# A change to a kernel

A Trainium2 kernel in raw Bass. Each change is traced through the code before it is run; then its result is given, and at the end why.

## The inputs

From the reference program:

~~~python
kernel_name = 'mk_seq_preln_d1_jaxref_r4_96f8ed'
_drawn_inputs = setup_inputs
def setup_inputs(seed: int=0):
    np.random.seed(seed)
    _w = jnp.asarray
    def _L0_attn_setup():
        import jax, jax.numpy as jnp
        import numpy as np
        B, T, D = (2, 512, 256)
        H = 16
        HD = D // H
        WINDOW = 128
        N_GLOBAL = 1
        SCALE = 1.0 / np.sqrt(HD)
        def _attend_mask(T):
            idx = jnp.arange(T)
            dist = jnp.abs(idx[:, None] - idx[None, :])
            attend = dist <= WINDOW
            glb = idx < N_GLOBAL
            attend = attend | glb[:, None] | glb[None, :]
            return attend
        key = jax.random.key(seed)
        ks = jax.random.split(key, 5)
        scale_w = 1.0 / np.sqrt(D)
        return {'x': jax.random.normal(ks[0], (B, T, D), dtype=jnp.float32), 'Wq': jax.random.normal(ks[1], (D, D), dtype=jnp.float32) * scale_w, 'Wk': jax.random.normal(ks[2], (D, D), dtype=jnp.float32) * scale_w, 'Wv': jax.random.normal(ks[3], (D, D), dtype=jnp.float32) * scale_w, 'Wo': jax.random.normal(ks[4], (D, D), dtype=jnp.float32) * scale_w}
    _L0_attn_in = _L0_attn_setup()
    def _L0_ffn_setup():
        import jax, jax.numpy as jnp
        import numpy as np
        def _bitlinear(x, w_latent):
            scale = jax.lax.stop_gradient(jnp.clip(jnp.mean(jnp.abs(w_latent), axis=1, keepdims=True), 1e-05, None))
            tern = jnp.clip(jnp.round(w_latent / scale), -1.0, 1.0)
            w = w_latent + jax.lax.stop_gradient(tern - w_latent)
            return x @ (w * scale).T
        key = jax.random.key(seed)
        ks = jax.random.split(key, 6)
        dim, hidden, rank = (256, 1024, 16)
        B, S = (4, 1024)
        x = jax.random.normal(ks[0], (B, S, dim), dtype=jnp.float32)
        w_fc = 0.02 * jax.random.normal(ks[1], (hidden, dim), dtype=jnp.float32)
        w_proj = 0.02 * jax.random.normal(ks[2], (dim, hidden), dtype=jnp.float32)
        u = 0.02 * jax.random.normal(ks[3], (hidden, rank), dtype=jnp.float32)
        v = 0.02 * jax.random.normal(ks[4], (rank, dim), dtype=jnp.float32)
        fast_b = jax.random.normal(ks[5], (rank, rank), dtype=jnp.float32)
        gate = jnp.float32(0.05)
        return {'x': x, 'fast_b': fast_b, 'w_fc': w_fc, 'w_proj': w_proj, 'u': u, 'v': v, 'gate': gate}
    _L0_ffn_in = _L0_ffn_setup()
    _d = {'L0_attn_x': _L0_attn_in['x'], 'L0_attn_Wq': _L0_attn_in['Wq'], 'L0_attn_Wk': _L0_attn_in['Wk'], 'L0_attn_Wv': _L0_attn_in['Wv'], 'L0_attn_Wo': _L0_attn_in['Wo'], 'L0_ffn_fast_b': _L0_ffn_in['fast_b'], 'L0_ffn_w_fc': _L0_ffn_in['w_fc'], 'L0_ffn_w_proj': _L0_ffn_in['w_proj'], 'L0_ffn_u': _L0_ffn_in['u'], 'L0_ffn_v': _L0_ffn_in['v'], 'L0_ffn_gate': _L0_ffn_in['gate']}
    _x0 = _d['L0_attn_x']
    _d['L0_attn_x'] = jax.random.normal(jax.random.fold_in(jax.random.key(seed), 1), (4, 2048, 256), dtype=_x0.dtype)
    del _x0
    return _d
def setup_inputs(seed=0):
    import zlib
    import numpy as np
    out = dict(_drawn_inputs(seed))
    spreads = {}
    factors = {'L0_ffn_fast_b': 8.0, 'L0_ffn_u': 8.0, 'L0_ffn_v': 8.0}
    for name, (base, spread) in spreads.items():
        noise = np.random.default_rng([zlib.crc32(name.encode()), seed]).standard_normal(out[name].shape)
        drawn = base * np.exp(spread * noise) if base else spread * noise
        out[name] = jnp.asarray(drawn.astype(out[name].dtype))
    for name, factor in factors.items():
        out[name] = (out[name] * factor).astype(out[name].dtype)
    return out
~~~

## The kernel

This version passes the check below. Parts that the changes do not touch are left out, as marked.

~~~python
from contextlib import ExitStack
import numpy as np
import concourse.bass as bass
from concourse import mybir
ACT = mybir.ActivationFunctionType
ALU = mybir.AluOpType
AX = mybir.AxisListType
F32 = mybir.dt.float32
F32R = mybir.dt.float32r
BF16 = mybir.dt.bfloat16
P = 128
B, T, D = 4, 2048, 256
H, HD = 16, 16
# ... lines 14 to 17 left out
KT = D // P
GT = 512
TB = GT // P
G = N // GT
GB = T // GT
VW = HD + 1
VROW = H * VW
# ... lines 25 to 28 left out
DMA = 16
# ... lines 30 to 36 left out
NQ = 4
# ... lines 38 to 45 left out
KROW = T // P * KPITCH
WINDOW = 3 * KPITCH
class Group:
    def __init__(self, g):
        self.g, self.par, self.half = g, g % 2, g // 2
        self.ring, self.turn = g % 4, g // 4
        self.batch, self.of_batch = g // GB, g % GB
# ... lines 53 to 58 left out
def step(body, i):
    body(lambda lag: Group(i - lag) if 0 <= i - lag < G else None)
def identity(pool, tile, sem):
    pool.memset(tile, 1.0).then_inc(sem, 1)
    pool.wait_ge(sem, 1)
    pool.affine_select(out=tile, in_=tile, compare_op=ALU.is_equal, fill=0.0, base=0,
                       pattern=[[-1, P]], channel_multiplier=1).then_inc(sem, 1)
class Norm:
    def __init__(self, nc, ctx, name, outer=None, powers=0):
# ... lines 68 to 81 left out
        self.s_step, self.s_sd, self.s_back, self.s_shift, self.s_scaled, self.s_power = (
            (outer or ctx).enter_context(nc.semaphore(f"{name}_{n}")) for n in ("step", "sd", "back", "shift", "scaled", "power"))
# ... lines 84 to 93 left out
    def spread(self, v, q):
        par, base = q.par, q.g * 3
        v.wait_ge(self.s_step, base + 1)
# ... lines 97 to 99 left out
        v.wait_ge(self.s_step, base + 2)
# ... lines 101 to 104 left out
    def rstd(self, v, q):
        par, base = q.par, q.g * 5
        v.wait_ge(self.s_sd, q.g + 1 - self.powers)
        v.reciprocal(self.r0[:], self.sd[:, par, :]).then_inc(self.s_back, 1)
        v.wait_ge(self.s_back, base + 1)
        v.tensor_tensor(self.t0[:], self.ve[:, par, :], self.r0[:], ALU.mult).then_inc(self.s_back, 1)
        v.wait_ge(self.s_back, base + 2)
        v.tensor_tensor(self.t0[:], self.t0[:], self.r0[:], ALU.mult).then_inc(self.s_back, 1)
        v.wait_ge(self.s_back, base + 3)
        v.tensor_scalar(self.t0[:], self.t0[:], -0.5, 1.5, ALU.mult, ALU.add).then_inc(self.s_back, 1)
        v.wait_ge(self.s_back, base + 4)
# ... lines 116 to 121 left out
    def rstd_power(self, v, q):
        ve = self.ve[:, q.par, :]
        for step, out in enumerate((self.r0[:], self.rs[:, q.par])):
            v.wait_ge(self.s_power, 4 * step + 2)
            v.tensor_tensor(self.t0[:], ve, self.r0[:], ALU.mult).then_inc(self.s_power, 1)
            v.wait_ge(self.s_power, 4 * step + 3)
            v.tensor_tensor(self.t0[:], self.t0[:], self.r0[:], ALU.mult).then_inc(self.s_power, 1)
            v.wait_ge(self.s_power, 4 * step + 4)
            v.tensor_scalar(self.t0[:], self.t0[:], -0.5, 1.5, ALU.mult, ALU.add).then_inc(self.s_power, 1)
            v.wait_ge(self.s_power, 4 * step + 5)
# ... lines 132 to 140 left out
    def root_eps(self, a, q):
        a.wait_ge(self.s_step, q.g * 3 + 3)
        a.activation(self.sd[:, q.par, :], self.mv[:, q.par, :, 1], ACT.Sqrt, bias=self.eps[:, 0:1]
                     ).then_inc(self.s_sd, 1)
    def factor_begin(self, v, q):
        base = q.g * 3
        v.wait_ge(self.s_sd, q.g + 1)
        v.reciprocal(self.r0[:], self.sd[:, q.par, :]).then_inc(self.s_back, 1)
        v.wait_ge(self.s_back, base + 1)
        v.scalar_tensor_tensor(out=self.t0[:], in0=self.mv[:, q.par, :, 1], scalar=EPS, in1=self.r0[:],
                               op0=ALU.add, op1=ALU.mult).then_inc(self.s_back, 1)
    def factor_end(self, v, q):
        base = q.g * 3
        v.wait_ge(self.s_back, base + 2)
        v.scalar_tensor_tensor(out=self.t0[:], in0=self.t0[:], scalar=-0.5, in1=self.r0[:],
                               op0=ALU.mult, op1=ALU.mult).then_inc(self.s_back, 1)
        v.wait_ge(self.s_back, base + 3)
        v.scalar_tensor_tensor(out=self.rs[:, q.par], in0=self.t0[:], scalar=1.5, in1=self.r0[:],
                               op0=ALU.add, op1=ALU.mult).then_inc(self.s_shift, 1)
        v.wait_ge(self.s_shift, q.g * 2 + 1)
        v.scalar_tensor_tensor(out=self.shift[:, q.par], in0=self.mv[:, q.par, :, 0], scalar=-1.0,
                               in1=self.rs[:, q.par], op0=ALU.mult, op1=ALU.mult).then_inc(self.s_shift, 1)
# ... lines 163 to 169 left out
    def scale(self, v, x, xn, q, blocks):
        par = q.par
        v.wait_ge(self.s_back, q.g * 5 + 5)
        for t in blocks:
            ins = v.tensor_scalar(xn[:, t, :], x[:, t, :], self.mv[:, par, t, 0:1], self.rs[:, par, t:t + 1],
                                  ALU.subtract, ALU.mult)
# ... lines 176 to 182 left out
        ins = pe.matmul(out, lhs_lo[k], rhs_hi[k], start=False, stop=(k == n - 1))
    return ins
def block_mask(pool, tile, groups, size, base, sem, value=1.0):
# ... lines 186 to 188 left out
    pool.affine_select(out=tile, in_=tile, compare_op=ALU.is_ge, fill=0.0, base=base,
                       pattern=[[-size, groups]], channel_multiplier=1).then_inc(sem[0], 1)
    pool.wait_ge(sem[0], start + 2)
    pool.affine_select(out=tile, in_=tile, compare_op=ALU.is_ge, fill=0.0, base=size - 1 - base,
                       pattern=[[size, groups]], channel_multiplier=-1).then_inc(sem[0], 1)
    sem[1] = start + 3
def stage_project(nc, x, attn_w, q_dram, k_dram, va_dram, o_dram, weights, sh):
    NB, QR, VS = T // P, 32, VROW + VW
    with ExitStack() as ctx:
        def sb(name, shape, dt=F32):
            return ctx.enter_context(nc.sbuf_tensor(f"p_{name}", shape, dt))
        def sem(name):
            return ctx.enter_context(nc.semaphore(f"p_{name}"))
        xb = sb("x", [P, 4, TB, D])
        xn = sb("xn", [P, 2, TB, D])
        xt_hi = sb("xt_hi", [P, 2, KT, GT], F32R)
        w_in = sb("w_in", [P, 3, KT, D])
        wt_hi = sb("wt_hi", [P, 2, KT, D], F32R)
        wt_lo = sb("wt_lo", [P, 2, KT, D], F32R)
        wv_hi = sb("wv_hi", [P, B, KT, D + H], F32R)
        wv_lo = sb("wv_lo", [P, B, KT, D + H], F32R)
        wq_t = sb("wq_t", [P, KT, D])
# ... lines 211 to 214 left out
        x0_t = sb("x0_t", [P, KT, B])
        head_of = sb("head_of", [P, KT, H])
        q0 = sb("q0", [P, KT, B])
        q0_d = sb("q0_diag", [P, KT, B, H])
# ... lines 219 to 221 left out
        ident = sb("ident", [P, P])
# ... lines 223 to 226 left out
        own = sb("own", [P, H, VW])
        seq_of = sb("seq_of", [P, B])
        m_tok, m_neg, m_diag = sb("m_tok", [P, B * H]), sb("m_neg", [B * H, 1]), sb("m_diag", [B * H, B * H])
        w0 = sb("w0", [P, B, NB, H])
        rden = sb("rden", [P, 1])
        picked = sb("picked", [P, H, VW])
        row, s_row = sh.row, sh.s_row0
        banks = [ctx.enter_context(nc.psum_tensor(f"p_bank{i}", [P, GT], F32)) for i in range(8)]
        t_bank, qk_bank, v_bank = banks[0:2], banks[2:6], banks[6:8]
        w_bank, x0_bank = (banks[2], banks[4], banks[6]), banks[7]
        c_bank = x0_bank[:, P:2 * P]
        turn_bank, over_bank, sum_bank, total_bank = banks[0], banks[1], banks[2], banks[3]
# ... lines 239 to 245 stand in the diff
        s_x = [sem(f"x_in{i}") for i in range(4)]
        s_t, s_hi, s_lo = sem("turned"), sem("xt_hi"), sem("xt_lo")
        s_qk, s_v = sem("qk"), sem("v")
        s_high, s_rest, s_mid, s_low, s_vout = (
            sem("high"), sem("rest"), sem("mid"), sem("low"), sem("v_out"))
        s_gap, s_key0, s_one = sem("gap"), sem("key0"), sem("one")
        s_qout, s_kout, s_vstored = [sem("q_out0"), sem("q_out1")], [sem("k_out0"), sem("k_out1")], sem("v_stored")
        s_mask = sem("mask")
# ... lines 254 to 256 left out
        x_v = x.rearrange("b (g t p) d -> (b g) p t d", t=TB, p=P)
        v_of = va[:].rearrange("p (b n) e -> p b n e", b=B)
        s0_of = v_of[:, :, :, VROW:VROW + H]
        LN, LF, LT, LP = 1, 2, 3, 4
# ... lines 261 to 263 left out
                return q_parts[:, q.par, u, place, :].rearrange("p (n e) -> p n e", e=P)
            return k_parts[:, q.par, u - KT, place, :].rearrange("p (n e) -> p n e", e=KPITCH)[:, :, 1:KPITCH]
        def blocks(bank):
            return bank[:].rearrange("p (n e) -> p n e", e=P)
        block = ctx.enter_context(nc.Block())
# ... lines 269 to 281 stand in the diff
                    sh.load_unit(sp, Unit(0), q_dram, k_dram)
                if q := at(LP):
                    rows = q_dram[bass.ds(q.g, 1)].rearrange("a i d s h m t -> (a i d) s (h m t)")
                    for part, done in ((HIGH, s_high), (MID, s_mid), (LOW, s_low)):
# ... lines 286 to 288 left out
                    rows = k_dram[bass.ds(q.g, 1)].rearrange("a i d s h m t -> (a i d) s (h m t)")
# ... lines 290 to 293 left out
                    sp.dma_start(va_dram[bass.ds(q.g * GT, GT), :].rearrange("(t p) n -> p t n", p=P),
                                 va[:, bass.ds(q.g * TB, TB), 0:VROW]).then_inc(s_vstored, DMA)
# ... lines 296 to 306 left out
        def _(pool):
            identity(pool, ident[:], s_id)
            count = [s_mask, 0]
            for k in range(KT):
                block_mask(pool, head_of[:, k, :], H, HD, k * P, count, QSCALE)
            pool.memset(va[:, :, 0:VROW].rearrange("p n (h e) -> p n h e", e=VW)[:, :, :, HD:VW], 1.0
                        ).then_inc(s_ones, 1)
            block_mask(pool, seq_of[:], B, QR, 0, count)
# ... lines 315 to 332 stand in the diff
                        pool.wait_ge(s_mid, q.g * 4 + u + 1)
                        pool.tensor_tensor(part_of(q, u, LOW), rest[:, u, :].rearrange("p (n e) -> p n e", e=P),
                                           part_of(q, u, MID), ALU.subtract).then_inc(s_low, 1)
                        if u < KT:
# ... lines 337 to 340 left out
                        if q.of_batch == 0:
                            wait(pool, s_gap, (q.g - 1) * KT + m + 1)
                            pool.tensor_tensor(key0[:, m, :], keys[:, :, 0, 1], one[:], ALU.mult).then_inc(s_key0, 1)
                            pool.wait_ge(s_key0, q.batch * KT + m + 1)
# ... lines 345 to 350 stand in the diff
            pool.wait_ge(s_v, G * TB)
            sh.pool_zeros(pool)
# ... lines 353 to 377 stand in the diff
                def turn():
                    if q := at(LT):
                        pe.wait_ge(norm.s_scaled, q.g + 1)
                        for k in range(KT):
                            wait(pe, s_lo, (q.g - 1) * KT + k + 1)
                            for t in range(TB):
                                ins = pe.transpose(t_bank[k][:, t * P:t * P + P],
                                                   xn[:, q.par, t, k * P:k * P + P], ident[:])
# ... lines 386 to 391 left out
                for u in range(2 * KT):
                    if u == KT + 1:
                        turn()
                    if q:
# ... lines 396 to 401 stand in the diff
                if q:
                    if q.g == 0:
# ... lines 404 to 410 stand in the diff
                        three_pass(pe, v_bank[t % 2][:, 0:D + H], [a[:, cut] for a in xh], [a[:, cut] for a in xl],
# ... lines 412 to 423 stand in the diff
            weights.pe_wo(pe)
            pe.wait_ge(s_vout, G * TB)
            weights.pe_w1(pe, 0)
            pe.wait_ge(s_rv, 1)
            pe.transpose(turn_bank[0:B * H, 0:P], m_tok[:], ident[:]).then_inc(s_rpe, 1)
# ... lines 429 to 434 stand in the diff
                    ins = pe.matmul(sum_bank[QR * b:QR * b + H, 0:VROW], w0[:, b, n, :], v_of[:, b, n, 0:VROW],
                                    start=(n == 0), stop=(n == NB - 1))
            ins.then_inc(s_rpe, 1)
            pe.wait_ge(s_rv, 7)
            pe.matmul(total_bank[0:B, 0:VROW], seq_of[:], picked[:].rearrange("p h e -> p (h e)"),
                      start=True, stop=True).then_inc(s_rpe, 1)
        @block.scalar
# ... lines 442 to 450 stand in the diff
                                         w_bank[w][:, k * D:(k + 1) * D].rearrange("p (i h d) -> p i h d", d=HD, h=NQ),
                                         ACT.Copy)
                ins.then_inc(s_whi, 1)
            def body(at):
                q, t, f = at(LP), at(LT), at(LF)
                def high(u):
# ... lines 457 to 459 left out
                    act.activation(part_of(q, u, HIGH), blocks(qk_bank[u]), ACT.Copy,
                                   scale=QSCALE if u < KT else 1.0).then_inc(s_high, 1)
                def mid(u):
                    act.wait_ge(s_rest, q.g * 4 + u + 1)
                    act.activation(part_of(q, u, MID), rest[:, u, :].rearrange("p (n e) -> p n e", e=P), ACT.Copy
                                   ).then_inc(s_mid, 1)
                def v(b):
                    act.wait_ge(s_v, q.g * TB + b + 1)
                    act.activation(va[:, bass.ds(q.g * TB + b, 1), :].rearrange("p a (h e) -> p (a h) e", e=VW)
                                   [:, :, 0:HD],
                                   v_bank[b % 2][:, 0:D + H].rearrange("p (h e) -> p h e", e=HD),
                                   ACT.Copy).then_inc(s_vout, 1)
                if t:
                    wait(act, s_t, (t.g - 2) * KT + KT)
# ... lines 474 to 480 stand in the diff
                if q:
                    high(1)
                if t:
# ... lines 484 to 489 stand in the diff
                        act.wait_ge(s_t, t.g * KT + k + 1)
                        act.activation(xt_hi[:, t.par, k, :], t_bank[k][:], ACT.Copy).then_inc(s_hi, 1)
                if q:
                    mid(0)
                    high(3)
                    if q.g == 0:
                        act.wait_ge(s_ones, 1)
                    v(0)
                    mid(1)
                    v(1)
                    mid(2)
                    v(2)
                    mid(3)
# ... lines 503 to 516 stand in the diff
            weights.act_w1(act, 0)
            weights.act_w1(act, 1)
            act.wait_ge(s_rv, 4)
            act.activation(w0[:].rearrange("p b n h -> p (b n h)"), w0[:].rearrange("p b n h -> p (b n h)"), ACT.Exp
# ... lines 521 to 527 stand in the diff
            dve.wait_ge(s_x0v, 1)
            dve.bn_aggr(x0_mv[:], x0_stats[:]).then_inc(s_x0v, 1)
            dve.wait_ge(s_x0v, 2)
            dve.tensor_scalar(x0_ve[:], x0_mv[:, 1:2], EPS, None, ALU.add).then_inc(s_x0v, 1)
            dve.wait_ge(s_x0sd, 1)
            dve.reciprocal(x0_r0[:], x0_sd[:]).then_inc(s_x0v, 1)
            dve.wait_ge(s_x0v, 4)
            dve.tensor_tensor(x0_t0[:], x0_ve[:], x0_r0[:], ALU.mult).then_inc(s_x0v, 1)
            dve.wait_ge(s_x0v, 5)
            dve.tensor_tensor(x0_t0[:], x0_t0[:], x0_r0[:], ALU.mult).then_inc(s_x0v, 1)
            dve.wait_ge(s_x0v, 6)
            dve.tensor_scalar(x0_t0[:], x0_t0[:], -0.5, 1.5, ALU.mult, ALU.add).then_inc(s_x0v, 1)
            dve.wait_ge(s_x0v, 7)
            dve.tensor_tensor(x0_rs[:], x0_t0[:], x0_r0[:], ALU.mult).then_inc(s_x0v, 1)
# ... lines 542 to 548 stand in the diff
                        w_bank[w][:, k * D:(k + 1) * D].rearrange("p (i h d) -> p i h d", d=HD, h=NQ),
                        wt_hi[:, w, k].bitcast(F32).rearrange("p (i d h) -> p i h d", d=HD, h=NQ), ALU.subtract)
                ins.then_inc(s_wlo, 1)
            def token_maxima(b):
                return dve.tensor_reduce(m_tok[:, b * H:(b + 1) * H], s0_of[:, b].rearrange("p n h -> p h n"), AX.X, ALU.max)
# ... lines 554 to 559 stand in the diff
                    if u < KT:
                        ins = dve.scalar_tensor_tensor(out=rest[:, u, :], in0=qk_bank[u][:], scalar=QSCALE,
                                                       in1=q_parts[:, q.par, u, PLACE[0][HIGH], :],
                                                       op0=ALU.mult, op1=ALU.subtract)
                    else:
                        ins = dve.tensor_tensor(rest[:, u, :].rearrange("p (n e) -> p n e", e=P), blocks(qk_bank[u]),
                                                part_of(q, u, HIGH), ALU.subtract)
# ... lines 567 to 569 left out
                if first:
                    dve.wait_ge(s_x[n.ring], (n.turn + 1) * DMA)
                    norm.blocks(dve, xb[:, n.ring], n, (0,))
                if f:
                    norm.factor_begin(dve, f)
                if q:
                    rest_of(1)
                if f:
# ... lines 578 to 583 stand in the diff
                        dve.tensor_tensor(xt_lo[:, t.par, k, :], t_bank[k][:],
                                          xt_hi[:, t.par, k, :].bitcast(F32), ALU.subtract).then_inc(s_lo, 1)
                if first:
                    norm.blocks(dve, xb[:, n.ring], n, (1,))
                if q:
                    rest_of(3)
                if first:
                    norm.blocks(dve, xb[:, n.ring], n, (2, 3))
                    norm.aggregate(dve, n)
# ... lines 593 to 595 left out
                if q and q.of_batch == 1 and q.batch:
                    dve.wait_ge(s_vout, q.batch * GB * TB)
                    token_maxima(q.batch - 1)
            for i in range(LT):
                step(body, i)
            dve.wait_ge(s_x0pe, 1)
            dve.tensor_copy(x0_t[:].rearrange("p k b -> p (k b)"), x0_bank[:, 0:KT * B]).then_inc(s_x0v, 1)
            w_low(0)
# ... lines 604 to 624 stand in the diff
            for i in range(LP, G + LP):
                step(body, i)
            dve.wait_ge(s_vout, G * TB)
            token_maxima(B - 1).then_inc(s_rv, 1)
            dve.wait_ge(s_rpe, 1)
            dve.tensor_reduce(m_neg[:], turn_bank[0:B * H, 0:P], AX.X, ALU.max, negate=True).then_inc(s_rv, 1)
            dve.wait_ge(s_rv, 2)
            dve.tensor_scalar(m_diag[:], ident[0:B * H, 0:B * H], m_neg[:, 0:1], None, ALU.mult).then_inc(s_rv, 1)
            dve.wait_ge(s_rpe, 2)
            for b in range(B):
                ins = dve.tensor_tensor(w0[:, b], s0_of[:, b],
                                        over_bank[:, b * H:(b + 1) * H].unsqueeze(1).broadcast_to([P, NB, H]), ALU.add)
# ... lines 637 to 641 left out
            dve.wait_ge(s_mask, MASKS)
            dve.reciprocal(rden[:], sum_bank[:, HD:VW]).then_inc(s_rv, 1)
            dve.wait_ge(s_rv, 5)
            dve.scalar_tensor_tensor(out=picked[:].rearrange("p h e -> p (h e)"), in0=sum_bank[:, 0:VROW],
                                     scalar=rden[:, 0:1], in1=own[:].rearrange("p h e -> p (h e)"),
                                     op0=ALU.mult, op1=ALU.mult).then_inc(s_rv, 2)
            dve.wait_ge(s_rpe, 4)
            dve.tensor_copy(row[:], total_bank[0:B, 0:VROW].rearrange("b (h e) -> b h e", h=H)[:, :, 0:HD]
# ... lines 650 to 659 left out
        body(lambda lag, i=i: Unit(i - lag) if 0 <= i - lag < UNITS else None)
# ... lines 661 to 663 left out
HEAD_COLS = 3 * GT
CUT_AHEAD, CUT_BEHIND, CUT_STEP = 0, 2, 3
# ... lines 666 to 669 left out
TURN_OF_M, TURN_OF_S, TURN_BANKS = 2, 5, 3
TURN_OF_TILE = tuple(j + (j >= TURN_OF_M) + (j >= TURN_OF_S - 1) for j in range(TILES))
# ... lines 672 to 681 left out
def in_group(gi, kb):
    return not (gi == 0 and kb == -1) and not (gi == GB - 1 and kb == TB)
class Weights:
    WORDS = 4 * KT * HID // 2 + 2 * KT * D + HID + 2 * KT * P + 2 * D + MH
    def __init__(self, nc, outer, wo, fast_b, w_fc, w_proj, u, v, gate):
        def sem(name):
            return outer.enter_context(nc.semaphore(f"w_{name}"))
# ... lines 689 to 700 left out
        self.s_u, self.s_mag, self.s_fill = sem("u"), sem("mag"), sem("fill")
# ... lines 702 to 705 left out
    def begin(self, nc, ctx, ident, ones, ring):
        def sb(name, shape, dt=F32):
            return ctx.enter_context(nc.sbuf_tensor(f"z_{name}", shape, dt))
        self.nc, self.ident, self.ones, self.ring = nc, ident, ones, ring
# ... lines 710 to 720 left out
        self.ident, self.ring = ident, ring
# ... lines 722 to 787 left out
    def dve_ternary(self, dve, w, half, nhalf, done, n):
# ... lines 789 to 793 left out
        dve.tensor_tensor(self.below[:], w, nhalf.broadcast_to([P, D]), ALU.is_lt).then_inc(self.s_low, 1)
# ... lines 795 to 797 left out
    def dve_low(self, dve):
# ... lines 799 to 812 left out
        dve.tensor_tensor(self.v_t[:, :, 0, 32:32 + RANK], self.v_low[:],
                          self.v_t[:, :, 0, 0:RANK].bitcast(F32), ALU.subtract).then_inc(self.s_lo, 1)
        dve.wait_ge(self.s_pc, 1)
        dve.tensor_tensor(self.wo_lo[:].rearrange("p k n -> p (k n)"), self.ring[0][:],
                          self.wo_hi[:].bitcast(F32).rearrange("p k n -> p (k n)"), ALU.subtract).then_inc(self.s_lo, 1)
# ... lines 818 to 862 left out
    def act_wo(self, act):
        act.wait_ge(self.s_pt, 1)
        act.activation(self.wo_hi[:].rearrange("p k n -> p (k n)"), self.ring[0][:], ACT.Copy).then_inc(self.s_pc, 1)
    def act_w1(self, act, n):
        k, c = n // 2, n % 2 * GT
        act.wait_ge(self.s_pt, 3 + n)
        act.activation(self.w1_t[:, k, c:c + GT], self.ring[(2 + n) % 4][:], ACT.Copy).then_inc(self.s_pc, 1)
    def act_u(self, act, n):
        act.wait_ge(self.s_pt, 7 + n)
        act.activation(self.u_t[:, n * GT:(n + 1) * GT], self.ring[2 + n][:], ACT.Copy).then_inc(self.s_pc, 1)
# ... lines 873 to 877 left out
    def act_mag(self, act):
        act.wait_ge(self.s_pt, 13)
        act.activation(self.mag_row[:], self.ring[0][:], ACT.Copy).then_inc(self.s_pc, 1)
class Shared:
    def __init__(self, nc, outer, ctx, row, band, weights_words):
        def sb(name, shape, dt=F32):
            return ctx.enter_context(nc.sbuf_tensor(f"e_{name}", shape, dt))
        def sem(name):
            return outer.enter_context(nc.semaphore(f"e_{name}"))
        self.nc, self.row, self.band = nc, row, band
        with ExitStack() as place:
            def over(name, shape, dt=F32):
                return place.enter_context(nc.sbuf_tensor(f"f_{name}", shape, dt))
            fill = NQ * KROW // 2 - 4 * TB * D
# ... lines 892 to 913 left out
        self.ident = sb("ident", [P, P])
# ... lines 915 to 932 left out
        self.s_band, self.s_zero, self.s_ones = sem("band"), sem("zero"), [sem(f"ones{q}") for q in range(UPG)]
# ... lines 934 to 951 left out
    def pool_band(self, pool):
# ... lines 953 to 955 left out
        for cols, sign in ((slice(1, KPITCH), 1), (slice(2 * KPITCH + 1, WINDOW), -1)):
            ins = pool.affine_select(out=band[:, cols], in_=band[:, cols], compare_op=ALU.is_ge, fill=NEG,
                                     base=0, pattern=[[sign, P]], channel_multiplier=-sign)
# ... lines 959 to 962 left out
    def ones_filled(self, eng, q):
        eng.memset(self.kt[q][SLOT_ROWS:P].bitcast(F32), TWO_ONES).then_inc(self.s_ones[q], 1)
# ... lines 965 to 970 left out
    def act_sums_read(self, act, u):
# ... lines 972 to 974 left out
        act.activation(self.turned[:, u.upar],
                       self.turn[TURN_OF_S % TURN_BANKS][:].rearrange("p (t h e) -> p t h e", t=TB, h=NQ)
                       [:, :, :, 0:VW], ACT.Copy).then_inc(self.s_s_read, 1)
# ... lines 978 to 980 left out
def stage_attend(nc, outer, block, q_dram, k_dram, va_dram, o_dram, sh, weights, feed):
    with ExitStack() as ctx:
        def sb(name, shape, dt=F32):
            return ctx.enter_context(nc.sbuf_tensor(f"a_{name}", shape, dt))
        def sem(name):
            return outer.enter_context(nc.semaphore(f"a_{name}"))
        kt, qw, ident, sums, turned, p0, t0, den, rden, num, ob = (
# ... lines 988 to 1000 left out
        s_init, s_ident, s_gate0 = sem("init"), sem("ident"), sem("gate0")
        s_zero, s_ones, s_load = sh.s_zero, sh.s_ones, sh.s_load
# ... lines 1003 to 1062 left out
        def _(pool):
# ... lines 1064 to 1066 left out
            pool.affine_select(out=gate0[:], in_=gate0[:], compare_op=ALU.is_gt, fill=0.0, base=-P,
                               pattern=[[0, NQ], [P, TB]], channel_multiplier=1).then_inc(s_gate0, 1)
# ... lines 1069 to 1071 left out
            for q in range(1, UPG):
                pool.wait_ge(s_ones[q], 1)
            def cut(u, half, side):
# ... lines 1075 to 1078 left out
                pool.affine_select(out=blocks, in_=blocks, compare_op=ALU.is_ge, fill=0.0, base=0,
                                   pattern=[[0, NQ // 2 * HEAD_COLS // P // CUT_STEP], [sign, P]],
                                   channel_multiplier=-sign).then_inc(s_cut, 1)
# ... lines 1082 to 1130 left out
        def _(pe):
            def body(at):
# ... lines 1133 to 1169 left out
                def score_bank(n):
# ... lines 1171 to 1173 left out
                    if n == 0:
                        if us.n == 0:
                            pe.wait_ge(s_init, 3)
                        if us.n < UPG:
                            pe.wait_ge(s_ones[us.hq], 1)
# ... lines 1179 to 1242 left out
        def _(act):
            act.wait_ge(s_ident, 2)
            act.activation(kt[0][SLOT_ROWS:P].bitcast(F32).rearrange("p h t -> p (h t)"),
                           ident[SLOT_ROWS:P, 0:1].broadcast_to([P - SLOT_ROWS, NQ * KROW // 2]), ACT.Copy,
                           bias=TWO_ONES, scale=0.0).then_inc(s_ones[0], 1)
# ... lines 1248 to 1253 left out
            def body(at):
                us, um, uo = at(L_SCORE), at(L_SHIFT), at(L_OUT)
                if uo:
                    act.wait_ge(s_sum, uo.n + 1)
                    wait(act, s_s, uo.n - 1)
                    act.activation(sums[:, uo.upar, :], sum_bank[:], ACT.Copy).then_inc(s_sumout, 1)
# ... lines 1260 to 1266 left out
                for c in range(CHUNKS):
# ... lines 1268 to 1275 left out
                    if um and c == 1:
                        act.wait_ge(s_rest, um.n + 1)
                        act.activation(shift[:, um.upar, MID, :], rest[:], ACT.Copy).then_inc(s_mid, 1)
# ... lines 1279 to 1293 left out
        def _(dve):
            dve.wait_ge(sh.s_band, 2)
            def body(at):
                ux, um, uo = at(L_MAX), at(L_SHIFT), at(L_OUT)
                for j in range(TILES):
# ... lines 1299 to 1304 left out
                    if ux:
                        t, h = divmod(j, NQ)
                        start, lo, hi = keys_of(ux.gi, t)
                        bank, c = turn[TURN_OF_TILE[j] % TURN_BANKS], h * TB + t
# ... lines 1309 to 1331 left out
class Feed:
    def __init__(self, nc, ctx, x, o_dram, sh, weights, out):
        def sem(name):
            return ctx.enter_context(nc.semaphore(f"f_{name}"))
        self.sh, self.w = sh, weights
        self.scaled = ctx.enter_context(nc.sbuf_tensor("f_scaled", [P, 2, 2 * D], F32))
        self.norm = Norm(nc, ctx, "n2", powers=1)
# ... lines 1339 to 1341 left out
        self.x_v = x.rearrange("b (g t p) d -> (b g) p t d", t=TB, p=P)
# ... lines 1343 to 1370 left out
    def load_x(self, sp, q):
        if q.g == 0:
            sp.wait_ge(self.sh.s_score, (UNITS - 2) * CHUNKS)
        wait(sp, self.s_out[q.ring], q.turn * DMA)
        sp.dma_start(self.sh.x_rows[:, q.ring], self.x_v[q.g]).then_inc(self.s_xin[q.ring], DMA)
# ... lines 1376 to 1380 left out
    def store(self, sp, q):
        sp.wait_ge(self.s_fin, q.g * KT + KT)
        sp.dma_start(self.out_v[q.g], self.sh.x_rows[:, q.ring]).then_inc(self.s_out[q.ring], DMA)
# ... lines 1384 to 1397 left out
    def pe_turn_norm(self, pe, q):
        pe.wait_ge(self.norm.s_scaled, q.g + 1)
# ... lines 1400 to 1455 left out
    def act_o_high(self, act, q):
        for k in range(KT):
            act.wait_ge(self.s_ot, q.g * KT + k + 1)
            wait(act, self.s_a, (q.g - 1) * 2 + 2)
            act.activation(self.sh.ot_hi[:, k, :], self.t_bank[k][:], ACT.Copy).then_inc(self.s_oth, 1)
    def act_norm_high(self, act, q):
        for k in range(KT):
            act.wait_ge(self.s_xt, q.g * KT + k + 1)
            wait(act, self.s_h, (q.g - 2) * MH + MH)
            act.activation(self.sh.xt_hi[:, q.par, k, :], self.t_bank[k][:], ACT.Copy).then_inc(self.s_hi, 1)
    def act_z_high(self, act, q):
        act.wait_ge(self.s_z, q.g + 1)
        wait(act, self.s_h, q.g * MH)
        act.activation(self.sh.zs[:], self.t_bank[0][:], ACT.Copy).then_inc(self.s_zhi, 1)
# ... lines 1470 to 1487 left out
    def dve_o_low(self, dve, q):
        for k in range(KT):
            dve.wait_ge(self.s_oth, q.g * KT + k + 1)
            dve.tensor_tensor(self.sh.ot_lo[:, k, :], self.t_bank[k][:], self.sh.ot_hi[:, k, :].bitcast(F32),
                              ALU.subtract).then_inc(self.s_otc, 1)
    def dve_x1(self, dve, q):
        dve.wait_ge(self.s_xin[q.ring], (q.turn + 1) * DMA)
# ... lines 1495 to 1504 left out
    def dve_norm_low(self, dve, q):
        for k in range(KT):
            dve.wait_ge(self.s_hi, q.g * KT + k + 1)
            dve.tensor_tensor(self.sh.xt_lo[:, q.par, k, :], self.t_bank[k][:],
                              self.sh.xt_hi[:, q.par, k, :].bitcast(F32), ALU.subtract).then_inc(self.s_lo, 1)
# ... lines 1510 to 1529 left out
def stage_feed(block, feed):
    sh, norm = feed.sh, feed.norm
    LX, LF, LB = 1, 2, 3
# ... lines 1533 to 1667 left out
~~~

## The check

Each version is built for the chip and then run in the instruction-level simulator with its race detector on. The run must end, and the outputs must be finite and agree with the reference within bounds. A version can fail by a data race, a semaphore race, a deadlock, NaN or inf, wrong values, a read of memory that it has not written, or a refusal by the build. The simulator fills memory that was never written with NaN and refuses most reads of bytes that still belong to an earlier tile.

## Change 1, to the kernel above

~~~diff
--- before.py
+++ after.py
@@ -239,7 +239,7 @@
         norm = Norm(nc, ctx, "n1")
         ones = sb("ones", [P, P])
         weights.begin(nc, ctx, ident, ones, (qk_bank[2], qk_bank[3], v_bank[0], v_bank[1]))
-        s_w, s_id, s_ones = sem("weights_in"), sem("ident"), sem("ones")
+        s_w, s_id, s_ones, s_tile1 = [sem(f"weights_in{w}") for w in range(3)], sem("ident"), sem("ones"), sem("ones_tile")
         s_wt, s_whi, s_wlo, s_wv = sem("w_turned"), sem("w_hi"), sem("w_lo"), sem("wv_copies")
         s_x0, s_x0v, s_x0sd, s_x0pe = sem("x0_in"), sem("x0_vector"), sem("x0_sd"), sem("x0_tensor")
         s_chi, s_clo = sem("c_hi"), sem("c_lo")
@@ -269,13 +269,21 @@
         @block.sync
         def _(sp):
             sp.dma_start(x0[:], x[:, 0:1, :].rearrange("b a d -> (b a) d")).then_inc(s_x0, DMA)
-            for w in range(3):
-                sp.dma_start(w_in[:, w], attn_w[w].rearrange("(m p) k -> p m k", p=P)).then_inc(s_w, DMA)
+            def load_x(q):
+                sp.dma_start(xb[:, q.ring], x_v[bass.ds(q.g, 1)].rearrange("a p t d -> (a p) t d")
+                             ).then_inc(s_x[q.ring], DMA)
+            def load_w(w):
+                sp.dma_start(w_in[:, w], attn_w[w].rearrange("(m p) k -> p m k", p=P)).then_inc(s_w[w], DMA)
+            load_x(Group(0))
+            load_w(0)
+            load_w(1)
+            load_x(Group(1))
+            load_w(2)
             def body(at):
                 if q := at(0):
                     wait(sp, norm.s_scaled, q.g - 4 + 1)
-                    sp.dma_start(xb[:, q.ring], x_v[bass.ds(q.g, 1)].rearrange("a p t d -> (a p) t d")
-                                 ).then_inc(s_x[q.ring], DMA)
+                    if q.g >= 2:
+                        load_x(q)
                     weights.load(sp, q.g)
                 if (q := at(LP)) and q.g == G - 2:
                     sp.wait_ge(s_t, G * KT)
@@ -315,18 +323,18 @@
             weights.pool_fill(pool)
             pool.memset(one[:], 1.0).then_inc(s_one, 1)
             pool.wait_ge(s_one, 1)
-            pool.memset(own[:], 0.0).then_inc(s_mask, 1)
-            pool.wait_ge(s_mask, count[1] + 1)
-            for b in range(B):
-                pool.affine_select(out=own[:], in_=own[:], compare_op=ALU.not_equal, fill=1.0, base=-QR * b,
-                                   pattern=[[-1, H], [0, VW]], channel_multiplier=1).then_inc(s_mask, 1)
-                pool.wait_ge(s_mask, count[1] + 2 + b)
-            pool.wait_ge(s_whi, 4)
-            pool.tensor_copy(wv_hi[:, 1:B, :, 0:D], wv_hi[:, 0:1, :, 0:D].broadcast_to([P, B - 1, KT, D])
-                             ).then_inc(s_wv, 1)
-            pool.wait_ge(s_wlo, 3)
-            pool.tensor_copy(wv_lo[:, 1:B, :, 0:D], wv_lo[:, 0:1, :, 0:D].broadcast_to([P, B - 1, KT, D])
-                             ).then_inc(s_wv, 1)
+            def own_mask():
+                pool.memset(own[:], 0.0).then_inc(s_mask, 1)
+                pool.wait_ge(s_mask, count[1] + 1)
+                for b in range(B):
+                    pool.affine_select(out=own[:], in_=own[:], compare_op=ALU.not_equal, fill=1.0, base=-QR * b,
+                                       pattern=[[-1, H], [0, VW]], channel_multiplier=1).then_inc(s_mask, 1)
+                    pool.wait_ge(s_mask, count[1] + 2 + b)
+            def wv_copies(b):
+                pool.wait_ge(s_whi, 4)
+                pool.tensor_copy(wv_hi[:, b, :, 0:D], wv_hi[:, 0, :, 0:D]).then_inc(s_wv, 1)
+                pool.wait_ge(s_wlo, 3)
+                pool.tensor_copy(wv_lo[:, b, :, 0:D], wv_lo[:, 0, :, 0:D]).then_inc(s_wv, 1)
             def body(at):
                 if q := at(LP):
                     for u in range(2 * KT):
@@ -345,6 +353,10 @@
                         pool.tensor_tensor(keys[:, :, :, 0], key0[:, m, :].unsqueeze(2).broadcast_to([P, PARTS, TB]),
                                            one[:].unsqueeze(2).broadcast_to([P, PARTS, TB]), ALU.mult
                                            ).then_inc(s_gap, 1)
+                    if 1 <= q.g < B:
+                        wv_copies(q.g)
+                    if q.g == GB:
+                        own_mask()
             sweep(body, LP)
             sh.pool_band(pool)
             pool.wait_ge(sh.s_band, 2)
@@ -353,25 +365,41 @@
             pool.wait_ge(sh.s_zero, Q_BUFS)
         @block.tensor
         def _(pe):
-            pe.wait_ge(s_id, 2)
-            for w in range(3):
-                pe.wait_ge(s_w, 3 * DMA)
+            def turn_w(w):
+                pe.wait_ge(s_w[w], DMA)
                 for k in range(KT):
                     for m in range(KT):
                         ins = pe.transpose(w_bank[w][:, k * D + m * P:k * D + m * P + P],
                                            w_in[:, w, m, k * P:k * P + P], ident[:])
                 ins.then_inc(s_wt, 1)
+            def idle_products(bank, count):
+                for n in range(count):
+                    pe.matmul(bank[:, 0:P], ones[:], ones[:], start=True, stop=True)
+            def first_queries():
+                pe.wait_ge(s_x0v, 10)
+                pe.wait_ge(s_whi, 2)
+                for m in range(KT):
+                    for k in range(KT):
+                        ins = pe.matmul(x0_bank[:, (KT + m) * B:(KT + m + 1) * B], wq_t[:, k, m * P:m * P + P],
+                                        x0_t[:, k, :], start=(k == 0), stop=(k == KT - 1))
+                ins.then_inc(s_x0pe, 1)
+            def key_factors():
+                pe.wait_ge(s_x0v, 12)
+                for k in range(KT):
+                    for m in range(KT):
+                        ins = pe.matmul(c_bank[:, k * B * H:(k + 1) * B * H], w_in[:, 1, m, k * P:k * P + P],
+                                        q0_d[:, m].rearrange("p b h -> p (b h)"), start=(m == 0), stop=(m == KT - 1))
+                ins.then_inc(s_x0pe, 1)
+            pe.wait_ge(s_tile1, 1)
+            idle_products(qk_bank[3], 10)
+            pe.wait_ge(s_id, 2)
             pe.wait_ge(s_x0v, 9)
             for k in range(KT):
                 ins = pe.transpose(x0_bank[:, k * B:(k + 1) * B], x0n[:, k * P:k * P + P], ident[0:B, 0:B])
             ins.then_inc(s_x0pe, 1)
-            pe.wait_ge(s_x0v, 10)
-            pe.wait_ge(s_whi, 1)
-            for m in range(KT):
-                for k in range(KT):
-                    ins = pe.matmul(x0_bank[:, (KT + m) * B:(KT + m + 1) * B], wq_t[:, k, m * P:m * P + P],
-                                    x0_t[:, k, :], start=(k == 0), stop=(k == KT - 1))
-            ins.then_inc(s_x0pe, 1)
+            turn_w(0)
+            turn_w(1)
+            idle_products(qk_bank[3], 8)
             def wv(tile, q):
                 return [tile[:, bass.ds(q.batch, 1), k, :].rearrange("p a n -> p (a n)") for k in range(KT)]
             def body(at):
@@ -396,6 +424,10 @@
                         w, m = u // KT, (u % KT) * P
                         if q.g == 0 and u % KT == 0:
                             pe.wait_ge(s_wlo, w + 1)
+                        if q.g == 0 and u == 1:
+                            turn_w(2)
+                        if q.g == 0 and u == 2:
+                            key_factors()
                         wait(pe, s_rest, (q.g - 1) * 4 + u + 1)
                         three_pass(pe, qk_bank[u][:], [wt_hi[:, w, k, m:m + P] for k in range(KT)],
                                    [wt_lo[:, w, k, m:m + P] for k in range(KT)], xh, xl).then_inc(s_qk, 1)
@@ -404,7 +436,7 @@
                         pe.wait_ge(s_wlo, 3)
                         pe.wait_ge(s_clo, 1)
                     if q.g == GB:
-                        pe.wait_ge(s_wv, 2)
+                        pe.wait_ge(s_wv, 2 * (B - 1))
                     for t in range(TB):
                         wait(pe, s_vout, q.g * TB + t - 1)
                         cut = slice(t * P, (t + 1) * P)
@@ -412,12 +444,7 @@
                                    wv(wv_hi, q), wv(wv_lo, q)).then_inc(s_v, 1)
             for i in range(LP):
                 step(body, i)
-            pe.wait_ge(s_x0v, 12)
-            for k in range(KT):
-                for m in range(KT):
-                    ins = pe.matmul(c_bank[:, k * B * H:(k + 1) * B * H], w_in[:, 1, m, k * P:k * P + P],
-                                    q0_d[:, m].rearrange("p b h -> p (b h)"), start=(m == 0), stop=(m == KT - 1))
-            ins.then_inc(s_x0pe, 1)
+            first_queries()
             for i in range(LP, G + LP):
                 step(body, i)
             pe.wait_ge(s_rest, G * 2 * KT)
@@ -429,6 +456,7 @@
             weights.pe_w1(pe, 1)
             pe.wait_ge(s_rv, 3)
             pe.matmul(over_bank[:, 0:B * H], ones[0:B * H, :], m_diag[:], start=True, stop=True).then_inc(s_rpe, 1)
+            idle_products(total_bank, 10)
             pe.wait_ge(s_rexp, 1)
             for n in range(NB):
                 for b in range(B):
@@ -442,9 +470,7 @@
         def _(act):
             act.wait_ge(s_x0v, 3)
             act.activation(x0_sd[:], x0_ve[:], ACT.Sqrt).then_inc(s_x0sd, 1)
-            act.wait_ge(s_wt, 1)
-            act.activation(wq_t[:].rearrange("p k n -> p (k n)"), w_bank[0][:], ACT.Copy).then_inc(s_whi, 1)
-            for w in range(2):
+            def w_high(w):
                 act.wait_ge(s_wt, w + 1)
                 for k in range(KT):
                     ins = act.activation(wt_hi[:, w, k].rearrange("p (i d h) -> p i h d", d=HD, h=NQ),
@@ -474,7 +500,7 @@
                     norm.scale_act(act, xb[:, t.ring], xn[:, t.par], t, (0, 1))
                 if q:
                     high(0)
-                if f:
+                if f and f.g != 1:
                     norm.root_eps(act, f)
                 if t:
                     norm.scale_act(act, xb[:, t.ring], xn[:, t.par], t, (2,))
@@ -484,6 +510,13 @@
                     norm.scale_act(act, xb[:, t.ring], xn[:, t.par], t, (3,))
                 if q:
                     high(2)
+                if q and q.g == 0:
+                    act.wait_ge(s_x0pe, 3)
+                    act.activation(wv_hi[:, :, :, D:D + H],
+                                   c_bank[:, 0:KT * B * H].rearrange("p (k b h) -> p b k h", k=KT, b=B), ACT.Copy
+                                   ).then_inc(s_chi, 1)
+                if t and t.g == 0:
+                    act.activation(wq_t[:].rearrange("p k n -> p (k n)"), w_bank[0][:], ACT.Copy).then_inc(s_whi, 1)
                 if t:
                     wait(act, s_v, (t.g - 2) * TB + TB)
                     for k in range(KT):
@@ -503,14 +536,13 @@
                     v(3)
             for i in range(LT):
                 step(body, i)
+            w_high(0)
+            step(body, LT)
+            w_high(1)
+            norm.root_eps(act, Group(1))
             act.wait_ge(s_wt, 3)
             act.activation(wv_hi[:, 0, :, 0:D], w_bank[2][:].rearrange("p (k n) -> p k n", k=KT), ACT.Copy
                            ).then_inc(s_whi, 1)
-            step(body, LT)
-            act.wait_ge(s_x0pe, 3)
-            act.activation(wv_hi[:, :, :, D:D + H],
-                           c_bank[:, 0:KT * B * H].rearrange("p (k b h) -> p b k h", k=KT, b=B), ACT.Copy
-                           ).then_inc(s_chi, 1)
             for i in range(LP, G + LP):
                 step(body, i)
             weights.act_wo(act)
@@ -521,7 +553,7 @@
                            ).then_inc(s_rexp, 1)
         @block.vector
         def _(dve):
-            dve.memset(ones[:], 1.0)
+            dve.memset(ones[:], 1.0).then_inc(s_tile1, 1)
             dve.memset(norm.eps[:], EPS)
             dve.wait_ge(s_x0, DMA)
             dve.bn_stats(x0_stats[:], x0[:]).then_inc(s_x0v, 1)
@@ -542,7 +574,7 @@
             dve.wait_ge(s_x0v, 8)
             dve.tensor_scalar(x0n[:], x0[:], x0_mv[:, 0:1], x0_rs[:], ALU.subtract, ALU.mult).then_inc(s_x0v, 1)
             def w_low(w):
-                dve.wait_ge(s_whi, w + 2)
+                dve.wait_ge(s_whi, (1, 3)[w])
                 for k in range(KT):
                     ins = dve.tensor_tensor(
                         wt_lo[:, w, k].rearrange("p (i d h) -> p i h d", d=HD, h=NQ),
@@ -554,6 +586,8 @@
             def body(at):
                 q, t, f, n = at(LP), at(LT), at(LF), at(LN)
                 first = n if n and n.g not in (1, 2) else None
+                if f and f.g == 1:
+                    f = None
                 def rest_of(u):
                     dve.wait_ge(s_high, q.g * 4 + u + 1)
                     wait(dve, s_low, (q.g - 1) * 4 + u + 1)
@@ -578,6 +612,11 @@
                     norm.factor_end(dve, f)
                 if q:
                     rest_of(2)
+                if q and q.g == 0:
+                    dve.wait_ge(s_chi, 1)
+                    dve.tensor_tensor(wv_lo[:, :, :, D:D + H],
+                                      c_bank[:, 0:KT * B * H].rearrange("p (k b h) -> p b k h", k=KT, b=B),
+                                      wv_hi[:, :, :, D:D + H].bitcast(F32), ALU.subtract).then_inc(s_clo, 1)
                 if t:
                     for k in range(KT):
                         dve.wait_ge(s_hi, t.g * KT + k + 1)
@@ -604,21 +643,19 @@
             dve.wait_ge(s_x[1], DMA)
             norm.blocks(dve, xb[:, 1], Group(1), range(TB))
             norm.aggregate(dve, Group(1))
+            step(body, LT)
             dve.wait_ge(s_x0pe, 2)
             dve.tensor_copy(q0[:].rearrange("p k b -> p (k b)"), x0_bank[:, KT * B:2 * KT * B]).then_inc(s_x0v, 1)
             dve.wait_ge(s_x0v, 11)
             dve.wait_ge(s_mask, 3 * KT)
             dve.tensor_tensor(q0_d[:], head_of[:].unsqueeze(2).broadcast_to([P, KT, B, H]),
                               q0[:].unsqueeze(3).broadcast_to([P, KT, B, H]), ALU.mult).then_inc(s_x0v, 1)
-            step(body, LT)
             w_low(1)
+            norm.factor_begin(dve, Group(1))
+            norm.factor_end(dve, Group(1))
             dve.wait_ge(s_whi, 4)
             dve.tensor_tensor(wv_lo[:, 0, :, 0:D], w_bank[2][:].rearrange("p (k n) -> p k n", k=KT),
                               wv_hi[:, 0, :, 0:D].bitcast(F32), ALU.subtract).then_inc(s_wlo, 1)
-            dve.wait_ge(s_chi, 1)
-            dve.tensor_tensor(wv_lo[:, :, :, D:D + H],
-                              c_bank[:, 0:KT * B * H].rearrange("p (k b h) -> p b k h", k=KT, b=B),
-                              wv_hi[:, :, :, D:D + H].bitcast(F32), ALU.subtract).then_inc(s_clo, 1)
             dve.wait_ge(s_x[2], DMA)
             norm.blocks(dve, xb[:, 2], Group(2), range(TB))
             norm.aggregate(dve, Group(2))
~~~

### Trace

1. The hunks in order.
- Names: `s_w` becomes three semaphores, and `s_tile1` is new.
- SP: x groups 0 and 1 are issued among the three weight loads; the body loads x only for `q.g >= 2`.
- Pool: `own_mask` moves to `q.g == GB`; the `wv_hi`/`wv_lo` copies split per batch at groups 1 to 3.
- PE: `turn_w`, `first_queries` and `key_factors` move, and `idle_products` (banks[5] and banks[3]) is new; the `s_wv` target becomes 6.
- ACT: the `wq_t` copy, `w_high`, the `c_bank` copy and `root_eps` of group 1 move.
- DVE: `w_low` targets become (1, 3); the `q0`, group 1 factor and `s_clo` work moves.

2. Loads. Each `s_w[w]` gets one DMA and PE waits `s_w[w] >= 16`, so a count cannot be filled by another load. The Trainium skill's DMA page says only the full 16 shows that the data landed. `s_x[0]` and `s_x[1]` get their first 16 from the prologue, and groups 4 and 5 reuse them behind `norm.s_scaled` 1 and 2. Groups 2 and 3 load in the body. Each group is loaded once.

3. Does the first idle product read unwritten `ones`? DVE's memset now carries `.then_inc(s_tile1, 1)` and PE waits for 1. The products write bank 5, which is `qk_bank[3]`, not a weight bank (banks 2, 4 and 6). The later u = 3 product is on PE too and follows the prologue in order. The operands are fp32 in SBUF and the outputs are 128 columns in PSUM.

4. `s_whi` on ACT. Steps 0 to 2 do not touch it. `w_high(0)` gives 1, `wq_t` inside step 3 (`t.g == 0`) gives 2, `w_high(1)` gives 3, and `wv_hi` gives 4. The waiters are `w_low(0)` at 1, `first_queries` at 2, `w_low(1)` at 3, the DVE `wv_lo` and the Pool copies at 4. Every target names its producer. `s_wlo` stays 1, 2, 3 on DVE.

5. Bank 2 lifetime. PE writes it in `turn_w(0)`; ACT reads it in `w_high(0)`, DVE in `w_low(0)`, then ACT again for `wq_t`. The next PE write is u = 0 of group 0. That write follows `wait_ge(s_wlo, 1)` and, through `first_queries`, `wait_ge(s_whi, 2)`, so both late readers are finished.

6. Can `w_low(0)` and the `wq_t` copy read bank 2 together? Before the change ACT did both reads before DVE was let in. Now `w_low(0)` starts at `s_whi` 1, while ACT runs step 3: four scale blocks of group 0, then `wq_t`. Group 0's factors come from DVE step 2, before `w_low(0)`, so no printed wait orders the pair. The skill's PSUM page counts read against read on one bank as a collision in hardware. Both accesses leave the bytes unchanged, so as a data dependency there is none. In time, DVE has two 256-column passes and ACT has four 256-column passes to finish first. The DVE work ahead of `w_low(0)` needs only `s_x0pe` 1, and PE produces that before `turn_w(0)`, on which `s_whi` 1 depends. An actual overlap looks unlikely, but it stays a residual risk.

7. Bank 7, in order. The x0 transpose (`s_x0pe` 1) is read into `x0_t` (`s_x0v` 10). `first_queries` waits 10 and gives `s_x0pe` 2. DVE reads `q0` (11) and forms `q0_d` (12). `key_factors` waits 12 and gives 3. ACT copies `c_bank` (`s_chi` 1), DVE subtracts (`s_clo` 1), and PE's first v product waits `s_clo` 1. Every change of engine has its wait. The accumulation groups are opened and closed one after another, so no start flag cuts an open one.

8. Bank 4 holds w = 1. PE's u = 2 waits `s_wlo` 2, after `w_low(1)`, and `w_low(1)` follows `w_high(1)` through `s_whi` 3. Bank 6 is written by `turn_w(2)` at u = 1. ACT `wv_hi` and DVE `wv_lo` read it, and v waits `s_wlo` 3. Both closed.

9. Does the start deadlock? PE step 3 turns group 0 after ACT's scaling, ACT writes `xt_hi`, and DVE step 3 writes `xt_lo`. ACT reaches `wq_t` before its `s_t` wait, so `first_queries` can run. DVE then makes 11 and 12, and `w_low(1)` needs `s_whi` 3, for which ACT, once past its step 3, needs only `s_wt` 2 from the prologue. `root_eps(Group(1))` needs `s_step` 6 from the earlier aggregate; DVE's `factor_begin` needs `s_sd` 2 from it. ACT then waits `s_wt` 3, from PE at u = 1, which stands behind `first_queries` and needs `s_wlo` 1, group 0's operands and the third weight load. No cycle.

10. Group 0 at step 4. PE: u = 0, `turn_w(2)`, u = 1, wait `s_wlo` 2, `key_factors`, u = 2, turn of group 1, u = 3. ACT: scale (0, 1), `high(0)`, `root_eps` of group 2, scale 2, `high(1)`, scale 3, `high(2)`, wait `s_x0pe` 3. The turn needs `s_scaled` 2, which follows scale 3 and needs no later `high` than `high(1)` before it, so PE can go on. DVE reaches `s_chi` after `rest_of(2)`, which needs `high(2)`, already issued before the copy. PE's v follows. No cycle.

11. Norm of group 1. `f` is dropped in both bodies only for `f.g == 1`, that is step 3. `s_sd` still goes 1, 2, 3. `factor_begin` waits `s_back` 4 and `factor_end` waits 5 and 6; then `s_shift` reaches 3 and 4. Group 2's aggregate reuses parity 0. DVE had already waited in step 3 for `s_hi` of group 0, which lies behind ACT's scaling of group 0, so parity 0 was free.

12. Pool copies. b = 1, 2, 3 give `s_wv` 2, 4, 6, and PE waits 6 at group 4, the first read of batch 1. Columns 0:D are disjoint from the D:D+H columns that ACT and DVE fill for all batches. Pool reaches group 3 without needing PE's group 4 v products, so the wait can be met.

13. Masks. `count[1]` is 3·2 + 3 = 9. `own_mask` waits 10, then 11 to 14, the same values as before, and DVE reads `own` only after `MASKS`. Its waits at 3·KT = 6 are unaffected. `sweep` is left out, but its groups carry Python indices elsewhere.

14. The tail's idle products write bank 3 after `s_rest` reached 64·... = G·4, so all qk readers are finished. The weight ring uses banks 4 to 7, and `total_bank` is rewritten later with `start=True`. The group count needs no further factor: G is 16, so the wait is simply 64.

15. Forecast. Data flow, counts and bank reuse close everywhere printed. The riskiest new access is ACT's `wq_t` read of bank 2: its later overwrite is closed by `pe.wait_ge(s_whi, 2)`, while its unordered company with DVE's `w_low(0)` read remains the one doubt. A pass is the more likely result, with a bank conflict as the alternative.

Verdict before the run: it passes the check (chance of passing: 77 in 100).

### Result

The version failed with a data race.

~~~text
PsumBankConflict: PSUM bank conflict (core 0): Activation READ(p_bank2) and the earlier DVE READ(p_bank2) both use PSUM bank 2, partitions 0-31, and nothing orders them: the earlier instruction is DVE instruction #27 and engine Activation is only synchronized with DVE instructions through #24.
Prior Instruction I-2555 : DVE TensorTensor out=[dt.float32r@p_wt_lo_set+256:[[1024, 128], [64, 4], [1, 4], [4, 16]]] in=[dt.float32@p_bank2_set+256:[[512, 128], [1, 256]], dt.float32@p_wt_hi_set+256:[[1024, 128], [64, 4], [1, 4], [4, 16]]] op=AluOpType.subtract  update:S[p_w_lo]++1
Current Instruction I-1853 : ACT Activation out=[dt.float32@p_wq_t_set:[[512, 128], [1, 512]]] in=[dt.float32@p_bank2_set:[[512, 128], [1, 512]], 0, 1, 0] func=ActivationFunctionType.Copy  update:S[p_w_hi]++1
~~~

## Trying a fix

Step 6 named this pair. The message's ACT instruction is the `wq_t` copy and DVE #27 is the second `k` pass of `w_low(0)`; both read `p_bank2`, while ACT's knowledge of DVE ends at #24. ACT must wait for `s_wlo` 1.

~~~diff
--- before.py
+++ after.py
@@ -517,4 +517,5 @@
                                    ).then_inc(s_chi, 1)
                 if t and t.g == 0:
+                    act.wait_ge(s_wlo, 1)
                     act.activation(wq_t[:].rearrange("p k n -> p (k n)"), w_bank[0][:], ACT.Copy).then_inc(s_whi, 1)
                 if t:
~~~

The first `s_wlo` increment sits on the last pass of `w_low(0)`, so both DVE reads of bank 2 end before ACT's copy. DVE issues that work before its step 3 and needs only `s_whi` 1, which `w_high(0)` gives before ACT's step 3, so no cycle arises. No count changes. Banks 4, 6 and 7 already have a wait between their readers. What remains is a second fault in left-out lines. Chance of passing: 88 in 100.

The patched version passed the check.

The run confirms that the added wait orders the two bank 2 reads and that no second fault appears in the simulator; the patched version was not run on a chip. It cures the fault. It gives up the overlap of ACT's `wq_t` copy with `w_low(0)`. The forecast's "needs only `s_whi` 1" is too narrow: in DVE's order `w_low(0)` also stands behind `dve.wait_ge(s_x0pe, 1)`.

## Why change 1 failed

The Trainium skill's PSUM page gives the rule: two engines that access one bank and quadrant at the same time conflict, even when both only read. Before the change, ACT made the `wq_t` copy first and `w_high(0)` second, and `w_low(0)` waited for `w + 2`, which is 2, so both ACT reads came before DVE's. After it, `w_high(0)` gives 1, `w_low(0)` waits only for that 1, and ACT makes the `wq_t` copy later, in step 3, with no wait that covers `w_low(0)`.

On a chip, reads that overlap raise `PSUM_COLLISION` and mostly return wrong data, by the same page. Whether these two would overlap there was not run.

The trace in hindsight. Step 6 found the exact pair and wrote that "no printed wait orders the pair", then weighed pass lengths and concluded that "an actual overlap looks unlikely". The check asks for an order, not for an overlap in time, so the missing wait already decided the case.

Step 5 had listed the bank 2 readers as DVE in `w_low(0)`, "then ACT again for `wq_t`", an order that no wait enforced. Step 6's remark that both accesses leave the bytes unchanged was beside the point, since the PSUM page it cited includes reads against reads. Its "needs only `s_x0pe` 1" is too narrow as well: in steps 1 and 2, ahead of `w_low(0)`, DVE also waits for `s_x[0]` and for `s_sd` 1 from ACT. Listing ACT's waits between `w_high(0)` and the copy would have shown none on `s_wlo`, the only semaphore that `w_low(0)` increments.

Step 15 said that bank reuse closes everywhere printed, yet kept this pair as a doubt. In bank 2 the `pe.wait_ge(s_whi, 2)` it named protects only against the later PE overwrite and does not keep the two readers apart.

Step 14 wrote "64·... = G·4". The count is `G * 2 * KT` = 16 · 4 = 64, and its conclusion stands.

To carry over. When a PSUM access, a read included, is moved past the semaphore count that used to admit another engine, look for an order between the two engines' accesses to that bank and quadrant, by one wait or through a chain of waits. If there is none, forecast a bank conflict, whatever the estimated timing.
